# A change to a kernel

A Trainium2 kernel in raw Bass. Each change is traced through the code before it is run; then its result is given, and at the end why.

## The inputs

The reference program's inputs, by name, type and shape:

~~~text
x: float32 [128, 128, 256]
adj: int32 [128, 128, 128]
L0_gnn_weight: float32 [3, 256, 256]
L0_gnn_w_ih: float32 [768, 256]
L0_gnn_w_hh: float32 [768, 256]
L0_gnn_b_ih: float32 [768]
L0_gnn_b_hh: float32 [768]
L1_gnn_W: float32 [256, 256]
L1_gnn_a: float32 [1, 512]
~~~

## The kernel

This version passes the check below. Parts that the changes do not touch are left out, as marked.

~~~python
from contextlib import ExitStack
import concourse.bass as bass
from concourse import mybir
F32 = mybir.dt.float32
F32R = mybir.dt.float32r
F16 = mybir.dt.float16
I32 = mybir.dt.int32
ALU = mybir.AluOpType
ACT = mybir.ActivationFunctionType
AX_X = mybir.AxisListType.X
P = 128
D = 256
KC = D // P
GROUP = 4
T = GROUP * P
LAYERS = 3
GATES = 3 * KC
ALPHA = 0.2
EPS = 1e-5
MASKED = -1e30
HSCALE = 2048.0
STEPS = ("hn0", "r0", "in0", "z0", "hn1", "r1", "in1", "z1")
SIDE = {
    (0, 0): [("residual", 1, 0, -1), ("update", 1, 2, 1, -1)],
    (0, 1): [("first_transpose", 1, 0, 0)],
    (0, 2): [("neighbours", 1, 0, 0, 0)],
    (0, 3): [("residual", 1, 1, -1)],
    (0, 4): [("first_transpose", 1, 1, 0), ("update", 0, 0, 0, 0)],
    (0, 5): [("neighbours", 1, 0, 1, 0)],
    (0, 6): [("att_transpose", 0, 0, -1), ("stats_att", 1, -1)],
    (0, 7): [("att_transpose", 0, 1, -1)],
    (1, 0): [("update", 0, 0, 1, 0), ("apply_att", 1, -1)],
    (1, 1): [("transpose", 0, 1, 0, 0), ("project", 0, 0, -1)],
    (1, 2): [("split_state", 0, 1, 0, 0)],
    (1, 3): [("transpose", 0, 1, 1, 0), ("project", 0, 1, -1)],
    (1, 4): [("update", 1, 0, 0, 0), ("neighbours", 0, 1, 0, 0)],
    (1, 5): [("split_state", 0, 1, 1, 0), ("project", 0, 2, -1)],
    (1, 6): [("neighbours", 0, 1, 1, 0)],
    (1, 7): [("project", 0, 3, -1)],
    (2, 0): [("update", 1, 0, 1, 0), ("att_transpose", 1, 0, -1)],
    (2, 1): [("transpose", 1, 1, 0, 0), ("scores", 0, -1)],
    (2, 2): [("split_state", 1, 1, 0, 0)],
    (2, 3): [("att_transpose", 1, 1, -1), ("softmax", 0, -1)],
    (2, 4): [("update", 0, 1, 0, 0), ("split_state", 1, 1, 1, 0), ("neighbours", 1, 1, 0, 0)],
    (2, 5): [("transpose", 1, 1, 1, 0), ("project", 1, 0, -1)],
    (2, 6): [("probs_transpose", 0, -1)],
    (2, 7): [("neighbours", 1, 1, 1, 0)],
    (3, 0): [("update", 0, 1, 1, 0)],
    (3, 1): [("transpose", 0, 2, 0, 0), ("project", 1, 1, -1)],
    (3, 2): [("split_state", 0, 2, 0, 0)],
    (3, 3): [("transpose", 0, 2, 1, 0), ("project", 1, 2, -1)],
    (3, 4): [("update", 1, 1, 0, 0), ("neighbours", 0, 2, 0, 0)],
    (3, 5): [("split_state", 0, 2, 1, 0), ("project", 1, 3, -1)],
    (3, 6): [("neighbours", 0, 2, 1, 0)],
    (3, 7): [("attend", 0, 0, -1)],
    (4, 0): [("update", 1, 1, 1, 0), ("scores", 1, -1)],
    (4, 1): [("transpose", 1, 2, 0, 0), ("attend", 0, 1, -1)],
    (4, 2): [("split_state", 1, 2, 0, 0), ("softmax", 1, -1)],
    (4, 3): [("transpose", 1, 2, 1, 0), ("stats_gnn", 0, 1)],
    (4, 4): [("update", 0, 2, 0, 0), ("neighbours", 1, 2, 0, 0)],
    (4, 5): [("probs_transpose", 1, -1), ("split_state", 1, 2, 1, 0), ("apply_gnn", 0, 1)],
    (4, 6): [("neighbours", 1, 2, 1, 0), ("split_gnn", 0, 1)],
    (4, 7): [("attend", 1, 0, -1)],
    (5, 0): [("residual", 0, 0, 0), ("update", 0, 2, 1, 0)],
    (5, 1): [("first_transpose", 0, 0, 1), ("attend", 1, 1, -1)],
    (5, 2): [("neighbours", 0, 0, 0, 1), ("stats_gnn", 1, 1)],
    (5, 3): [("residual", 0, 1, 0)],
    (5, 4): [("first_transpose", 0, 1, 1), ("update", 1, 2, 0, 0)],
    (5, 5): [("neighbours", 0, 0, 1, 1), ("stats_att", 0, 0)],
    (5, 6): [("apply_gnn", 1, 1)],
    (5, 7): [("split_gnn", 1, 1), ("apply_att", 0, 0)],
}
SETUP_SIDE = {
    9: [("stats_gnn", 0)],
    17: [("stats_gnn", 1), ("apply_gnn", 0), ("split_gnn", 0)],
    21: [("first_transpose", 0, 0)],
    22: [("neighbours", 0, 0)],
    23: [("first_transpose", 0, 1)],
    24: [("neighbours", 0, 1)],
}
HEAD = [("apply_gnn", 1), ("split_gnn", 1)]
TAIL = [("residual", 1, 0), ("update", 1, 2, 1), ("residual", 1, 1), ("att_transpose", 0, 0), ("stats_att", 1),
        ("att_transpose", 0, 1), ("project", 0, 0), ("project", 0, 1), ("project", 0, 2), ("project", 0, 3),
        ("apply_att", 1), ("scores", 0), ("att_transpose", 1, 0), ("att_transpose", 1, 1), ("softmax", 0),
        ("project", 1, 0), ("project", 1, 1), ("project", 1, 2), ("project", 1, 3),
        ("probs_transpose", 0), ("scores", 1), ("softmax", 1), ("attend", 0, 0), ("attend", 0, 1), ("probs_transpose", 1),
        ("attend", 1, 0), ("attend", 1, 1)]
def per_group(p, a):
    return p * 2 + a + 1
def per_chunk(p, a, c):
    return p * 4 + 2 * a + c + 1
def per_graph(p, a, b):
    return p * 8 + 4 * a + b + 1
def per_gate(p, a, layer, c):
    return p * 12 + 4 * layer + 2 * a + c + 1
def per_later_layer(p, a, layer, c):
    return p * 8 + 4 * (layer - 1) + 2 * a + c + 1
def per_load(p):
    return p * 16 + 16
def wait_reached(engine, semaphore, count):
    if not (isinstance(count, int) and count < 1):
        engine.wait_ge(semaphore, count)
def graph_blocks(nc, x, adj, weight, w_ih, w_hh, b_ih, b_hh, att_w, att_a, out):
    graphs = x.shape[0]
    pairs = graphs // (2 * GROUP)
    assert x.shape[1:] == (P, D) and weight.shape[0] == LAYERS and graphs == pairs * 2 * GROUP
    ctx = ExitStack()
    with ctx:
        def sb(name, shape, dtype):
            return ctx.enter_context(nc.sbuf_tensor(name, shape, dtype))
        def sem(name):
            return ctx.enter_context(nc.semaphore(name))
        ident = sb("ident", [P, P], F32)
        wi_hi = sb("wi_hi", [P, LAYERS, KC, 3 * D], F32R)
        wi_lo = sb("wi_lo", [P, LAYERS, KC, 3 * D], F32R)
        wh_hi = sb("wh_hi", [P, KC, 3 * D], F32R)
        wh_lo = sb("wh_lo", [P, KC, 3 * D], F32R)
        wa_hi = sb("wa_hi", [P, KC, D + 2], F32R)
        wa_lo = sb("wa_lo", [P, KC, D + 2], F32R)
        bih = sb("bih", [P, GATES], F32)
        bhh = sb("bhh", [P, GATES], F32)
        b_rz = sb("b_rz", [P, 4], F32)
        b_hn = sb("b_hn", [P, KC], F32)
        consts = sb("consts", [P, 4, GROUP], F32)
        quarter, per_d, eps, minus_half = (consts[:, i, :] for i in range(4))
        def both(name, shape, dtype):
            return [sb(f"{name}{a}", shape, dtype) for a in range(2)]
# ... lines 128 to 138 left out
        def bank(name):
            return ctx.enter_context(nc.psum_tensor(name, [P, 512], F32))
        nb_bank, t_bank = bank("nb_bank"), bank("t_bank")
        KINDS = ("gnn", "att")
# ... lines 143 to 151 left out
        LN_STEPS = 10
        first_ht_hi_ready, nb_hi_ready = sem("first_ht_hi_ready"), sem("nb_hi_ready")
        first_ht_lo_ready, nb_lo_ready = sem("first_ht_lo_ready"), sem("nb_lo_ready")
        h_lo_ready, x1_ready = sem("h_lo_ready"), sem("x1_ready")
        nb_done, first_t_done = sem("nb_done"), sem("first_t_done")
# ... lines 157 to 159 left out
        def dram_group(view, index):
            return view[bass.ds(index, 1)].rearrange("n t b d -> (n t) b d")
        def exists(p):
            return not isinstance(p, int) or 0 <= p < pairs
        def load_gnn(sp, p, a):
            index = sp.snap(p * 2 + a)
            wait_reached(sp, relu_gnn_ready, per_group(p - 1, a))
            sp.dma_start(x_in[a][:], dram_group(x_v, index)).then_inc(x_in_loaded[a], 16)
            wait_reached(sp, adj_s_ready, per_group(p - 1, a))
            sp.dma_start(adj_in[a][:], dram_group(adj_v, index)).then_inc(adj_in_loaded[a], 16)
        def statistics(kind, source):
            for b in range(GROUP):
                last = nc.vector.bn_stats(stats[kind][:, b, :], source[:, b, :])
            last.then_inc(stats_ready[kind], 1)
        def stats_gnn(dve, p, a):
            dve.wait_ge(x_in_loaded[a], per_load(p))
            wait_reached(dve, ln_step["gnn"], (per_group(p, a) - 1) * LN_STEPS)
            statistics("gnn", x_in[a])
            dve.wait_ge(adj_in_loaded[a], per_load(p))
            wait_reached(dve, nb_done, per_gate(p - 1, a, 2, 1))
            nc.vector.tensor_scalar(adj_s[a][:], adj_in[a][:], 0.0, 1.0 / HSCALE, ALU.not_equal,
                                    ALU.mult).then_inc(adj_s_ready, 1)
        def split_gnn(dve, p, a):
            dve.wait_ge(first_h_hi_ready, per_group(p, a))
            for c in range(KC):
                last = nc.vector.scalar_tensor_tensor(h_lo[a][:, c], relu_gnn[:, :, c * P:(c + 1) * P], HSCALE,
                                                      h_hi[a][:, c], ALU.mult, ALU.subtract)
            last.then_inc(first_h_lo_ready, 1)
        def norm(kind, source, target, ready):
            rstd, shift = ln[kind][7], ln[kind][9]
            for b in range(GROUP):
                last = nc.scalar.activation(target[:, b, :], source[:, b, :], ACT.Relu,
                                            bias=shift[:, b:b + 1], scale=rstd[:, b:b + 1])
            last.then_inc(ready, 1)
        def apply_gnn(act, p, a):
            wait_reached(act, first_t_done, per_chunk(p, a, 0) - 1)
            wait_reached(act, first_h_lo_ready, per_group(p, a) - 1)
            act.wait_ge(ln_step["gnn"], per_group(p, a) * LN_STEPS)
            norm("gnn", x_in[a], relu_gnn, relu_gnn_ready)
            wait_reached(act, nb_done, per_gate(p - 1, a, 2, 1))
            act.wait_ge(relu_gnn_ready, per_group(p, a))
            for c in range(KC):
                last = nc.scalar.activation(h_hi[a][:, c], relu_gnn[:, :, c * P:(c + 1) * P], ACT.Copy,
                                            scale=HSCALE)
            last.then_inc(first_h_hi_ready, 1)
        def norm_factors(pool, kind, p, a, last_read):
            base = (per_group(p, a) - 1) * LN_STEPS
            st = stats[kind]
            total, gap, m2, gap2, gap2_4, m2_d, var, rstd, scaled, shift, var_eps = ln[kind]
            step = ln_step[kind]
            pool.wait_ge(stats_ready[kind], per_group(p, a))
            wait_reached(pool, last_read, per_group(p, a) - 1)
            nc.gpsimd.tensor_tensor(total, st[:, :, 1], st[:, :, 4], ALU.add).then_inc(step, 1)
            nc.gpsimd.tensor_tensor(gap, st[:, :, 1], st[:, :, 4], ALU.subtract).then_inc(step, 1)
            nc.gpsimd.tensor_tensor(m2, st[:, :, 2], st[:, :, 5], ALU.add).then_inc(step, 1)
            pool.wait_ge(step, base + 2)
            nc.gpsimd.tensor_tensor(scaled, total, minus_half, ALU.mult)
            nc.gpsimd.tensor_tensor(gap2, gap, gap, ALU.mult).then_inc(step, 1)
            pool.wait_ge(step, base + 3)
            nc.gpsimd.tensor_tensor(m2_d, m2, per_d, ALU.mult).then_inc(step, 1)
            pool.wait_ge(step, base + 4)
            nc.gpsimd.tensor_tensor(gap2_4, gap2, quarter, ALU.mult).then_inc(step, 1)
            pool.wait_ge(step, base + 6)
            nc.gpsimd.tensor_tensor(var, gap2_4, m2_d, ALU.add).then_inc(step, 1)
            pool.wait_ge(step, base + 7)
            nc.gpsimd.tensor_tensor(var_eps, var, eps, ALU.add).then_inc(step, 1)
            pool.wait_ge(step, base + 8)
            nc.gpsimd.tensor_tensor(rstd, var_eps, minus_half, ALU.pow).then_inc(step, 1)
            pool.wait_ge(step, base + 9)
            nc.gpsimd.tensor_tensor(shift, scaled, rstd, ALU.mult).then_inc(step, 1)
        def products(bank_ap, terms, start=True, stop=True):
            todo = [m for w_hi, w_lo, d_hi, d_lo in terms for m in ((w_hi, d_hi), (w_hi, d_lo), (w_lo, d_hi))]
            for i, (w, d) in enumerate(todo):
                last = nc.tensor.matmul(bank_ap, w, d, start=start and i == 0,
                                        stop=stop and i == len(todo) - 1)
            return last
        def group_transposes(source, blocks):
            for b in range(GROUP):
                last = nc.tensor.transpose(t_bank[:, b * P:(b + 1) * P], blocks(source, b), ident[:])
            return last
        def first_transpose_pe(pe, p, a, c):
            pe.wait_ge(relu_gnn_ready, per_group(p, a))
            wait_reached(pe, first_ht_lo_ready, per_chunk(p, a, c) - 1)
            wait_reached(pe, x1_ready, per_chunk(p - 1, a, c))
            group_transposes(relu_gnn, lambda s, b: s[:, b, c * P:(c + 1) * P]).then_inc(first_t_done, 1)
        def neighbours_pe(pe, p, a, layer, c):
            n = per_gate(p, a, layer, c)
            if layer == 0:
                pe.wait_ge(first_h_lo_ready, per_group(p, a))
                pe.wait_ge(adj_s_ready, per_group(p, a))
            else:
                pe.wait_ge(h_lo_ready, per_later_layer(p, a, layer, c))
            wait_reached(pe, nb_lo_ready, n - 1)
# ... lines 253 to 258 left out
        def first_transpose_act(act, p, a, c):
            act.wait_ge(first_t_done, per_chunk(p, a, c))
            nc.scalar.activation(ht[a][:, c, :], t_bank[:], ACT.Copy)
            nc.scalar.activation(ht_hi[0][a][:, c, :], t_bank[:], ACT.Copy).then_inc(first_ht_hi_ready, 1)
        def neighbours_act(act, p, a, layer, c):
            act.wait_ge(nb_done, per_gate(p, a, layer, c))
            nc.scalar.activation(nb_hi[a][:, c, :], nb_bank[:], ACT.Copy).then_inc(nb_hi_ready, 1)
        def low_part(lo, whole, hi, ready):
            nc.vector.tensor_tensor(lo, whole, hi.bitcast(F32), ALU.subtract).then_inc(ready, 1)
        def first_transpose_dve(dve, p, a, c):
            dve.wait_ge(first_ht_hi_ready, per_chunk(p, a, c))
            low_part(ht_lo[0][a][:, c, :], t_bank[:], ht_hi[0][a][:, c, :], first_ht_lo_ready)
        def neighbours_dve(dve, p, a, layer, c):
            dve.wait_ge(nb_hi_ready, per_gate(p, a, layer, c))
            low_part(nb_lo[a][:, c, :], nb_bank[:], nb_hi[a][:, c, :], nb_lo_ready)
        with ExitStack() as setup:
            def tmp(name, shape, dtype=F32):
                return setup.enter_context(nc.sbuf_tensor(name, shape, dtype))
# ... lines 277 to 285 left out
            banks = [setup.enter_context(nc.psum_tensor(f"setup_bank{i}", [P, 512], F32)) for i in range(4)]
            LOADS = ("ih", "w", "hh", "att", "col", "bih", "bhh")
            loaded = {what: setup.enter_context(nc.semaphore(f"{what}_loaded")) for what in LOADS}
            ident_ready = setup.enter_context(nc.semaphore("ident_ready"))
            bank_full = setup.enter_context(nc.semaphore("bank_full"))
            hi_ready = setup.enter_context(nc.semaphore("hi_ready"))
            bank_read = setup.enter_context(nc.semaphore("bank_read"))
            bias_step = setup.enter_context(nc.semaphore("bias_step"))
            COLS = (slice(0, 2 * D), slice(2 * D, 3 * D))
            HALF = (slice(0, 3 * P), slice(3 * P, 6 * P))
# ... lines 296 to 303 left out
            def setup_order(fill, side):
                for n, (what, where, which) in enumerate(fills):
                    fill(n, what, where, which)
                    for stage, *group in SETUP_SIDE.get(n, ()):
                        if stage in side:
                            side[stage](0, *group)
            def split_target(what, where, which):
                if what == "ih":
                    return ih_hi[:, where, HALF[which]], ih_lo[:, where, HALF[which]], 1.0
                if what == "w":
                    layer, e = where
                    return w_hi[:, layer, e, :], w_lo[:, layer, e, :], 1.0
                if what == "hh":
                    return wh_hi[:, where, COLS[which]], wh_lo[:, where, COLS[which]], (0.5 if which else 1.0)
                if what == "att":
                    return wa_hi[:, where, :], wa_lo[:, where, :], 1.0
                layer, k = where
                return wi_hi[:, layer, k, COLS[which]], wi_lo[:, layer, k, COLS[which]], 1.0
            with nc.Block() as block:
                @block.sync
                def _(sp):
                    sp.dma_start(raw_ih[:], w_ih.rearrange("(c p) e -> p c e", p=P)).then_inc(loaded["ih"], 16)
                    sp.dma_start(raw_w[:], weight.rearrange("l (c p) e -> p l c e", p=P)).then_inc(loaded["w"], 16)
                    load_gnn(sp, 0, 0)
                    sp.dma_start(raw_hh[:], w_hh.rearrange("(c p) e -> p c e", p=P)).then_inc(loaded["hh"], 16)
                    load_gnn(sp, 0, 1)
                    sp.dma_start(raw_att[:], att_w.rearrange("(c p) f -> p c f", p=P)).then_inc(loaded["att"], 16)
                    with nc.allow_non_contiguous_dma(reason="small vectors, once"):
                        sp.dma_start(att_col[:], att_a.rearrange("o (w k p) -> p (o w) k", w=2, p=P)).then_inc(loaded["col"], 16)
                        sp.dma_start(bih[:], b_ih.rearrange("(c p) -> p c", p=P)).then_inc(loaded["bih"], 16)
                        sp.dma_start(bhh[:], b_hh.rearrange("(c p) -> p c", p=P)).then_inc(loaded["bhh"], 16)
                @block.gpsimd
                def _(pool):
                    nc.gpsimd.memset(ident[:], 0.0).then_inc(ident_ready, 1)
                    nc.gpsimd.memset(quarter, 0.25)
                    nc.gpsimd.memset(per_d, 1.0 / D)
                    nc.gpsimd.memset(eps, EPS)
                    nc.gpsimd.memset(minus_half, -0.5).then_inc(ident_ready, 1)
                    pool.wait_ge(ident_ready, 2)
                    nc.gpsimd.affine_select(out=ident[:], in_=ident[:], compare_op=ALU.not_equal, fill=1.0, base=0,
                                            pattern=[[-1, P]], channel_multiplier=1).then_inc(ident_ready, 1)
                    setup_order(lambda *fill: None, {
                        "stats_gnn": lambda p, a: norm_factors(pool, "gnn", p, a, relu_gnn_ready)})
                @block.tensor
                def _(pe):
                    def fill(n, what, where, which):
                        bank = banks[n % 4]
                        if what != "wi":
# ... lines 352 to 354 left out
                        if what == "ih":
                            for j in range(3):
                                last = nc.tensor.transpose(bank[:, j * P:(j + 1) * P],
                                                           raw_ih[:, 3 * which + j, where * P:(where + 1) * P], ident[:])
                        elif what == "w":
                            layer, e = where
# ... lines 361 to 363 left out
                        elif what == "hh":
                            for j in range(4 if which == 0 else 2):
                                last = nc.tensor.transpose(bank[:, j * P:(j + 1) * P],
                                                           raw_hh[:, 4 * which + j, where * P:(where + 1) * P], ident[:])
                        elif what == "att":
                            for j in range(KC):
# ... lines 370 to 372 left out
                            for j in range(KC):
                                last = nc.tensor.matmul(bank[:, D:D + 2], raw_att[:, j, where * P:(where + 1) * P],
                                                        att_col[:, :, j], start=(j == 0), stop=(j == KC - 1))
                        else:
                            layer, k = where
                            cols = COLS[which]
                            pe.wait_ge(bank_read, transposed)
                            last = products(bank[:, 0:cols.stop - cols.start],
# ... lines 381 to 383 left out
                    pe.wait_ge(ident_ready, 3)
                    setup_order(fill, {"first_transpose": lambda *which: first_transpose_pe(pe, *which),
                                       "neighbours": lambda p, a, c: neighbours_pe(pe, p, a, 0, c)})
                @block.scalar
                def _(act):
                    def fill(n, *which):
                        hi, _, scale = split_target(*which)
                        act.wait_ge(bank_full, n + 1)
                        nc.scalar.activation(hi, banks[n % 4][:, 0:hi.shape[-1]], ACT.Copy,
                                             scale=scale).then_inc(hi_ready, 1)
                    setup_order(fill, {"apply_gnn": lambda p, a: apply_gnn(act, p, a),
                                       "first_transpose": lambda *which: first_transpose_act(act, *which),
                                       "neighbours": lambda p, a, c: neighbours_act(act, p, a, 0, c)})
                @block.vector
                def _(dve):
                    def fill(n, *which):
                        hi, lo, scale = split_target(*which)
                        dve.wait_ge(hi_ready, n + 1)
                        nc.vector.scalar_tensor_tensor(lo, banks[n % 4][:, 0:lo.shape[-1]], scale, hi.bitcast(F32),
                                                       ALU.mult, ALU.subtract).then_inc(bank_read, 1)
                    setup_order(fill, {"stats_gnn": lambda p, a: stats_gnn(dve, p, a),
                                       "split_gnn": lambda p, a: split_gnn(dve, p, a),
                                       "first_transpose": lambda *which: first_transpose_dve(dve, *which),
                                       "neighbours": lambda p, a, c: neighbours_dve(dve, p, a, 0, c)})
                    for what in ("bih", "bhh"):
# ... lines 409 to 430 left out
        pt_hi = sb("pt_hi", [P, GROUP, P], F32R)
        pt_lo = sb("pt_lo", [P, GROUP, P], F32R)
        row_max = sb("row_max", [P, GROUP], F32)
        minus_max = sb("minus_max", [P, GROUP], F32)
        row_sum = sb("row_sum", [P, GROUP], F32)
        row_inv = sb("row_inv", [P, GROUP], F32)
        hn_bank, r_bank, in_bank, z_bank = bank("hn_bank"), bank("r_bank"), bank("in_bank"), bank("z_bank")
        w_bank, s_bank = bank("w_bank"), bank("s_bank")
        def project_bank(p, b):
            return (w_bank, hn_bank, r_bank, in_bank)[b] if isinstance(p, int) and p == pairs - 1 else w_bank
        def attend_bank(p, half):
            return (z_bank, nb_bank)[half] if isinstance(p, int) and p == pairs - 1 else w_bank
        x_res_loaded = [sem(f"x_res_loaded{a}") for a in range(2)]
        adj_att_loaded = [sem(f"adj_att_loaded{a}") for a in range(2)]
        out_stored = [sem(f"out_stored{a}") for a in range(2)]
        hn_done, r_done, in_done, z_done = sem("hn_done"), sem("r_done"), sem("in_done"), sem("z_done")
        t_done, res_t_done, att_t_done = sem("t_done"), sem("res_t_done"), sem("att_t_done")
        wh_done, s2_done, probs_t_done, attend_done = (sem("wh_done"), sem("s2_done"), sem("probs_t_done"),
                                                       sem("attend_done"))
        hn_ready, tanh_r_ready, n_ready, tanh_z_ready = (sem("hn_ready"), sem("tanh_r_ready"), sem("n_ready"),
                                                         sem("tanh_z_ready"))
        ht_hi_ready = sem("ht_hi_ready")
        h_hi_ready = sem("h_hi_ready")
        relu_att_ready = sem("relu_att_ready")
        ut_hi_ready, wh_hi_ready, prob_ready, pt_hi_ready = (sem("ut_hi_ready"), sem("wh_hi_ready"),
                                                             sem("prob_ready"), sem("pt_hi_ready"))
        rn_ready, n_pre_ready, diff_ready, zdiff_ready, h_ready = (sem("rn_ready"), sem("n_pre_ready"),
                                                                   sem("diff_ready"), sem("zdiff_ready"),
                                                                   sem("h_ready"))
        ht_lo_ready = sem("ht_lo_ready")
        ut_lo_ready, wh_lo_ready, pt_lo_ready = sem("ut_lo_ready"), sem("wh_lo_ready"), sem("pt_lo_ready")
        mask_ready, sum_ready, leaky_ready, masked_ready, max_ready, minus_max_ready = (
            sem("mask_ready"), sem("sum_ready"), sem("leaky_ready"), sem("masked_ready"), sem("max_ready"),
            sem("minus_max_ready"))
        inv_ready, row_scale_ready, out_ready = sem("inv_ready"), sem("row_scale_ready"), sem("out_ready")
        def slots(p, gate, side):
            for slot in range(2 * LAYERS):
                for step in range(len(STEPS)):
                    gate(p, slot % 2, slot // 2, STEPS[step][:-1], step // 4)
                    for stage, *which, offset in SIDE.get((slot, step), ()):
                        if stage in side and exists(p + offset):
                            side[stage](p + offset, *which)
        def all_pairs(engine, gate, side):
            for stage, *which in HEAD:
                if stage in side:
                    side[stage](0, *which)
            slots(0, gate, side)
            with engine.Fori(1, pairs - 1) as p:
                slots(p, gate, side)
            slots(pairs - 1, gate, side)
            for stage, *which in TAIL:
                if stage in side:
                    side[stage](pairs - 1, *which)
        with nc.Block() as block:
            @block.sync
            def _(sp):
                def store(p, a):
                    index = sp.snap(p * 2 + a)
                    sp.wait_ge(out_ready, per_chunk(p, a, 1))
                    sp.dma_start(dram_group(out_v, index), x_res[a][:]).then_inc(out_stored[a], 16)
                def load_att(p, a):
                    index = sp.snap(p * 2 + a)
                    wait_reached(sp, out_stored[a], per_load(p - 1))
                    sp.dma_start(x_res[a][:], dram_group(x_v, index)).then_inc(x_res_loaded[a], 16)
                    wait_reached(sp, mask_ready, per_group(p - 1, a))
                    sp.dma_start(adj_att[a][:], dram_group(adj_v, index)).then_inc(adj_att_loaded[a], 16)
                def pair(p):
                    for a in range(2):
                        if exists(p + 1):
                            load_gnn(sp, p + 1, a)
                    for a in range(2):
                        if exists(p - 1):
                            store(p - 1, a)
                        load_att(p, a)
                pair(0)
                with sp.Fori(1, pairs - 1) as p:
                    pair(p)
                pair(pairs - 1)
                for a in range(2):
# ... lines 510 to 513 left out
            def _(pe):
                def gate(p, a, layer, name, c):
                    n = per_gate(p, a, layer, c)
                    row = {"hn": 4, "r": 0, "in": 4, "z": 2}[name] + c
                    cols = slice(row * P, (row + 1) * P)
                    from_h = [(wh_hi[:, k, cols], wh_lo[:, k, cols], ht_hi[layer % 2][a][:, k, :],
                               ht_lo[layer % 2][a][:, k, :]) for k in range(KC)]
                    from_nb = [(wi_hi[:, layer, k, cols], wi_lo[:, layer, k, cols], nb_hi[a][:, k, :],
                                nb_lo[a][:, k, :]) for k in range(KC)]
                    if name == "hn":
                        if c == 0 and layer == 0:
                            pe.wait_ge(first_ht_lo_ready, per_chunk(p, a, 1))
                        elif c == 0:
                            pe.wait_ge(ht_lo_ready, per_later_layer(p, a, layer, 1))
                        wait_reached(pe, hn_ready, n - 1)
                        products(hn_bank[:], from_h).then_inc(hn_done, 1)
                    elif name == "r":
                        wait_reached(pe, tanh_r_ready, n - 1)
                        products(r_bank[:], from_h, stop=False)
                        if c == 0:
                            pe.wait_ge(nb_lo_ready, per_gate(p, a, layer, 1))
                        products(r_bank[:], from_nb, start=False).then_inc(r_done, 1)
                    elif name == "in":
                        wait_reached(pe, n_pre_ready, n - 1)
                        products(in_bank[:], from_nb).then_inc(in_done, 1)
                    else:
                        wait_reached(pe, tanh_z_ready, n - 1)
                        products(z_bank[:], from_h + from_nb).then_inc(z_done, 1)
                def columns_of(source, b):
                    return source[:, b * P:(b + 1) * P]
                def transpose(p, a, layer, c):
                    pe.wait_ge(h_ready, per_gate(p, a, layer - 1, c))
                    wait_reached(pe, h_lo_ready, per_later_layer(p, a, layer, c) - 1)
                    if layer == 1 and a == 0 and c == 0:
                        pe.wait_ge(first_ht_lo_ready, per_chunk(p, 1, 1))
                    if layer == 1 and (a, c) != (0, 1):
                        before = {(0, 0): (0, 1), (1, 0): (1, 0), (1, 1): (1, 1)}[a, c]
                        wait_reached(pe, ut_lo_ready, per_chunk(p - 1, *before))
                    group_transposes(ht[a][:, c, :], columns_of).then_inc(t_done, 1)
                def residual(p, a, c):
                    pe.wait_ge(h_ready, per_gate(p, a, LAYERS - 1, c))
                    wait_reached(pe, x1_ready, per_chunk(p, a, c) - 1)
                    if a == 0 and c == 0:
                        pe.wait_ge(h_lo_ready, per_later_layer(p, 1, 2, 1))
                    if exists(p + 1) and (a, c) != (0, 0):
                        before = (0, 0) if a == 0 else ((0, 1) if c == 0 else (1, 0))
                        pe.wait_ge(first_ht_lo_ready, per_chunk(p + 1, *before))
                    group_transposes(ht[a][:, c, :], columns_of).then_inc(res_t_done, 1)
                def att_transpose(p, a, c):
                    pe.wait_ge(relu_att_ready, per_group(p, a))
                    wait_reached(pe, ut_lo_ready, per_chunk(p, a, c) - 1)
                    if a == 0 and c == 0:
                        pe.wait_ge(x1_ready, per_chunk(p, 1, 1))
                        if exists(p + 1):
                            pe.wait_ge(first_ht_lo_ready, per_chunk(p + 1, 1, 1))
                    if a == 1 and exists(p + 1):
                        before = (0, 1) if c == 0 else (1, 0)
                        pe.wait_ge(h_lo_ready, per_later_layer(p + 1, before[0], 1, before[1]))
                    group_transposes(relu_att, lambda s, b: s[:, b, c * P:(c + 1) * P]).then_inc(att_t_done, 1)
                def project(p, a, b):
                    n = per_graph(p, a, b)
                    pe.wait_ge(ut_lo_ready, per_chunk(p, a, 1))
                    last_pair = project_bank(p, 1) is not w_bank
                    wait_reached(pe, wh_lo_ready, n - 4 if last_pair else n - 1)
                    if a == 0 and b == 0:
                        wait_reached(pe, out_ready, per_chunk(p - 1, 1, 1))
                    if last_pair and a == 0 and b == 0:
                        pe.wait_ge(hn_ready, per_gate(p, 1, LAYERS - 1, 1))
                        pe.wait_ge(tanh_r_ready, per_gate(p, 1, LAYERS - 1, 1))
                        pe.wait_ge(n_pre_ready, per_gate(p, 1, LAYERS - 1, 1))
                    nodes = slice(b * P, (b + 1) * P)
                    products(project_bank(p, b)[:, 0:D + 2],
                             [(ut_hi[:, k, nodes], ut_lo[:, k, nodes], wa_hi[:, k, :], wa_lo[:, k, :])
                              for k in range(KC)]).then_inc(wh_done, 1)
                def scores(p, a):
                    pe.wait_ge(wh_lo_ready, per_graph(p, a, GROUP - 1))
                    wait_reached(pe, pt_lo_ready, per_group(p, a) - 1)
                    for b in range(GROUP):
                        last = nc.tensor.transpose(s_bank[:, b * P:(b + 1) * P],
                                                   s12[a][:, b, 1:2].broadcast_to([P, P]), ident[:])
                    last.then_inc(s2_done, 1)
                def probs_transpose(p, a):
                    pe.wait_ge(prob_ready, per_group(p, a))
                    for b in range(GROUP):
                        last = nc.tensor.transpose(s_bank[:, b * P:(b + 1) * P], prob[:, b, :], ident[:])
                    last.then_inc(probs_t_done, 1)
                def attend(p, a, half):
                    n = per_chunk(p, a, half)
                    pe.wait_ge(pt_lo_ready, per_group(p, a))
                    pe.wait_ge(wh_lo_ready, per_graph(p, a, GROUP - 1))
                    last_pair = attend_bank(p, half) is not w_bank
                    if last_pair and a == 0:
                        pe.wait_ge(tanh_z_ready, per_gate(p, 1, LAYERS - 1, 1))
                        pe.wait_ge(nb_lo_ready, per_gate(p, 1, LAYERS - 1, 1))
                    else:
                        wait_reached(pe, out_ready, n - 2 if last_pair else n - 1)
                    if a == 0 and half == 0:
                        pe.wait_ge(wh_lo_ready, per_graph(p, 1, GROUP - 1))
                    for i in range(2):
                        b = 2 * half + i
                        last = products(attend_bank(p, half)[:, i * D:(i + 1) * D],
                                        [(pt_hi[:, b, :], pt_lo[:, b, :], wh_out_hi[a][:, b, :], wh_out_lo[a][:, b, :])])
                    last.then_inc(attend_done, 1)
                all_pairs(pe, gate, {
                    "first_transpose": lambda *which: first_transpose_pe(pe, *which), "transpose": transpose, "residual": residual,
                    "att_transpose": att_transpose, "neighbours": lambda *which: neighbours_pe(pe, *which),
                    "project": project, "scores": scores, "probs_transpose": probs_transpose, "attend": attend})
            @block.scalar
            def _(act):
                def gate(p, a, layer, name, c):
                    n = per_gate(p, a, layer, c)
                    if name == "hn":
                        act.wait_ge(hn_done, n)
                        wait_reached(act, rn_ready, n - 2)
                        nc.scalar.activation(hn_b[c][:], hn_bank[:], ACT.Identity,
                                             bias=b_hn[:, c:c + 1]).then_inc(hn_ready, 1)
                    elif name == "r":
                        act.wait_ge(r_done, n)
                        wait_reached(act, rn_ready, n - 2)
                        nc.scalar.activation(tanh_r[c][:], r_bank[:], ACT.Tanh, bias=b_rz[:, c:c + 1],
                                             scale=0.5).then_inc(tanh_r_ready, 1)
                    elif name == "z":
                        act.wait_ge(n_pre_ready, n)
                        wait_reached(act, h_ready, n - 2)
                        nc.scalar.activation(n_out[c][:], n_pre[c][:], ACT.Tanh,
                                             bias=bih[:, 4 + c:5 + c]).then_inc(n_ready, 1)
                        act.wait_ge(z_done, n)
                        wait_reached(act, zdiff_ready, n - 2)
                        nc.scalar.activation(tanh_z[c][:], z_bank[:], ACT.Tanh, bias=b_rz[:, 2 + c:3 + c],
                                             scale=0.5).then_inc(tanh_z_ready, 1)
                def split_state(p, a, layer, c):
                    act.wait_ge(h_ready, per_gate(p, a, layer - 1, c))
                    nc.scalar.activation(ht_hi[layer % 2][a][:, c, :], ht[a][:, c, :],
                                         ACT.Copy).then_inc(ht_hi_ready, 1)
                def apply_att(p, a):
                    wait_reached(act, att_t_done, per_chunk(p, a, 0) - 1)
                    act.wait_ge(ln_step["att"], per_group(p, a) * LN_STEPS)
                    norm("att", x_res[a], relu_att, relu_att_ready)
                def transpose(p, a, layer, c):
                    act.wait_ge(t_done, per_later_layer(p, a, layer, c))
                    nc.scalar.activation(h_hi[a][:, c].rearrange("p b t -> p (b t)"), t_bank[:], ACT.Copy,
                                         scale=HSCALE).then_inc(h_hi_ready, 1)
                def att_transpose(p, a, c):
                    act.wait_ge(att_t_done, per_chunk(p, a, c))
                    wait_reached(act, wh_done, per_graph(p, a, 0) - 1)
                    nc.scalar.activation(ut_hi[:, c, :], t_bank[:], ACT.Copy).then_inc(ut_hi_ready, 1)
                def project(p, a, b):
                    act.wait_ge(wh_done, per_graph(p, a, b))
                    nc.scalar.activation(wh_out_hi[a][:, b, :], project_bank(p, b)[:, 0:D], ACT.Copy).then_inc(wh_hi_ready, 1)
                def softmax(p, a):
                    act.wait_ge(minus_max_ready, per_group(p, a))
                    wait_reached(act, probs_t_done, per_group(p, a) - 1)
                    for b in range(GROUP):
                        last = nc.scalar.activation(prob[:, b, :], score[:, b, :], ACT.Exp,
                                                    bias=minus_max[:, b:b + 1], accum_out=row_sum[:, b:b + 1])
                    last.then_inc(prob_ready, 1)
                def probs_transpose(p, a):
                    act.wait_ge(probs_t_done, per_group(p, a))
                    nc.scalar.activation(pt_hi[:].rearrange("p b t -> p (b t)"), s_bank[:],
                                         ACT.Copy).then_inc(pt_hi_ready, 1)
                all_pairs(act, gate, {
                    "apply_gnn": lambda p, a: apply_gnn(act, p, a), "apply_att": apply_att, "split_state": split_state,
                    "first_transpose": lambda *which: first_transpose_act(act, *which), "transpose": transpose,
                    "att_transpose": att_transpose, "neighbours": lambda *which: neighbours_act(act, *which),
                    "project": project, "softmax": softmax,
                    "probs_transpose": probs_transpose})
            @block.vector
            def _(dve):
                def gate(p, a, layer, name, c):
                    n = per_gate(p, a, layer, c)
                    if name == "r":
                        dve.wait_ge(hn_ready, n)
                        dve.wait_ge(tanh_r_ready, n)
                        wait_reached(dve, n_ready, n - 2)
                        nc.vector.scalar_tensor_tensor(n_pre[c][:], tanh_r[c][:], 1.0, hn_b[c][:], ALU.add,
                                                       ALU.mult).then_inc(rn_ready, 1)
                    elif name == "in":
                        dve.wait_ge(rn_ready, n)
                        dve.wait_ge(in_done, n)
                        nc.vector.tensor_tensor(n_pre[c][:], n_pre[c][:], in_bank[:], ALU.add).then_inc(n_pre_ready, 1)
                def update(p, a, layer, c):
                    n = per_gate(p, a, layer, c)
                    dve.wait_ge(n_ready, n)
                    wait_reached(dve, h_ready, n - 2)
                    nc.vector.tensor_tensor(diff[c][:], ht[a][:, c, :], n_out[c][:], ALU.subtract).then_inc(diff_ready, 1)
                    dve.wait_ge(diff_ready, n)
                    dve.wait_ge(tanh_z_ready, n)
                    nc.vector.scalar_tensor_tensor(diff[c][:], tanh_z[c][:], 1.0, diff[c][:], ALU.add,
                                                   ALU.mult).then_inc(zdiff_ready, 1)
                    dve.wait_ge(zdiff_ready, n)
                    nc.vector.scalar_tensor_tensor(ht[a][:, c, :], diff[c][:], 0.5, n_out[c][:], ALU.mult,
                                                   ALU.add).then_inc(h_ready, 1)
                def split_state(p, a, layer, c):
                    q = layer % 2
                    dve.wait_ge(ht_hi_ready, per_later_layer(p, a, layer, c))
                    low_part(ht_lo[q][a][:, c, :], ht[a][:, c, :], ht_hi[q][a][:, c, :], ht_lo_ready)
                def stats_att(p, a):
                    dve.wait_ge(x1_ready, per_chunk(p, a, 1))
                    wait_reached(dve, ln_step["att"], (per_group(p, a) - 1) * LN_STEPS)
                    statistics("att", x_res[a])
                def transpose(p, a, layer, c):
                    dve.wait_ge(h_hi_ready, per_later_layer(p, a, layer, c))
                    nc.vector.scalar_tensor_tensor(h_lo[a][:, c].rearrange("p b t -> p (b t)"), t_bank[:], HSCALE,
                                                   h_hi[a][:, c].rearrange("p b t -> p (b t)"), ALU.mult,
                                                   ALU.subtract).then_inc(h_lo_ready, 1)
                def residual(p, a, c):
                    dve.wait_ge(x_res_loaded[a], per_load(p))
                    dve.wait_ge(res_t_done, per_chunk(p, a, c))
                    part = x_res[a][:, :, c * P:(c + 1) * P]
                    nc.vector.tensor_tensor(part, part, t_bank[:].rearrange("p (b t) -> p b t", b=GROUP),
                                            ALU.add).then_inc(x1_ready, 1)
                def att_transpose(p, a, c):
                    dve.wait_ge(ut_hi_ready, per_chunk(p, a, c))
                    low_part(ut_lo[:, c, :], t_bank[:], ut_hi[:, c, :], ut_lo_ready)
                def project(p, a, b):
                    dve.wait_ge(wh_hi_ready, per_graph(p, a, b))
                    nc.vector.tensor_copy(s12[a][:, b, :], project_bank(p, b)[:, D:D + 2])
                    low_part(wh_out_lo[a][:, b, :], project_bank(p, b)[:, 0:D], wh_out_hi[a][:, b, :], wh_lo_ready)
                def scores(p, a):
                    n = per_group(p, a)
                    dve.wait_ge(adj_att_loaded[a], per_load(p))
# ... lines 735 to 751 left out
                    nc.vector.tensor_scalar(minus_max[:], row_max[:], -1.0, None, ALU.mult).then_inc(minus_max_ready, 1)
                def probs_transpose(p, a):
                    n = per_group(p, a)
                    dve.wait_ge(prob_ready, n)
                    nc.vector.reciprocal(row_inv[:], row_sum[:]).then_inc(inv_ready, 1)
                    dve.wait_ge(inv_ready, n)
                    nc.vector.scalar_tensor_tensor(row_scale[a][:], row_max[:], 0.5 * MASKED, row_inv[:], ALU.is_gt,
                                                   ALU.mult).then_inc(row_scale_ready, 1)
                    dve.wait_ge(pt_hi_ready, n)
                    low_part(pt_lo[:].rearrange("p b t -> p (b t)"), s_bank[:],
                             pt_hi[:].rearrange("p b t -> p (b t)"), pt_lo_ready)
                def attend(p, a, half):
                    dve.wait_ge(attend_done, per_chunk(p, a, half))
                    dve.wait_ge(row_scale_ready, per_group(p, a))
                    for i in range(2):
                        b = 2 * half + i
                        last = nc.vector.scalar_tensor_tensor(x_res[a][:, b, :], attend_bank(p, half)[:, i * D:(i + 1) * D],
                                                              row_scale[a][:, b:b + 1], x_res[a][:, b, :], ALU.mult,
                                                              ALU.add)
                    last.then_inc(out_ready, 1)
                all_pairs(dve, gate, {
                    "stats_gnn": lambda p, a: stats_gnn(dve, p, a), "split_gnn": lambda p, a: split_gnn(dve, p, a),
                    "stats_att": stats_att,
                    "update": update, "split_state": split_state,
                    "first_transpose": lambda *which: first_transpose_dve(dve, *which),
                    "transpose": transpose, "residual": residual, "att_transpose": att_transpose,
                    "neighbours": lambda *which: neighbours_dve(dve, *which), "project": project, "scores": scores,
                    "probs_transpose": probs_transpose, "attend": attend})
            @block.gpsimd
            def _(pool):
                all_pairs(pool, lambda *step: None, {
                    "stats_gnn": lambda p, a: norm_factors(pool, "gnn", p, a, relu_gnn_ready),
                    "stats_att": lambda p, a: norm_factors(pool, "att", p, a, relu_att_ready)})
_INS = ["x", "adj", "L0_gnn_weight", "L0_gnn_w_ih", "L0_gnn_w_hh", "L0_gnn_b_ih", "L0_gnn_b_hh", "L1_gnn_W",
        "L1_gnn_a"]
def kernel(**inputs):
# ... lines 788 to 793 left out
    for name in _INS:
        a = _np.ascontiguousarray(inputs[name])
        arrays[f"in_{name}_dram"] = a
        args.append(nc.dram_tensor(f"in_{name}_dram", a.shape, _mybir.dt.from_np(a.dtype), kind="ExternalInput").ap())
    out = nc.dram_tensor("out_dram", inputs["x"].shape, _mybir.dt.float32, kind="ExternalOutput").ap()
# ... lines 799 to 802 left out
~~~

## The check

Each version is built for the chip and then run in the instruction-level simulator with its race detector on. The run must end, and the outputs must be finite and agree with the reference within bounds. A version can fail by a data race, a semaphore race, a deadlock, NaN or inf, wrong values, a read of memory that it has not written, or a refusal by the build. The simulator fills memory that was never written with NaN and refuses most reads of bytes that still belong to an earlier tile.

## Change 1, to the kernel above

~~~diff
--- before.py
+++ after.py
@@ -79,12 +79,19 @@
     24: [("neighbours", 0, 1)],
 }
 HEAD = [("apply_gnn", 1), ("split_gnn", 1)]
-TAIL = [("residual", 1, 0), ("update", 1, 2, 1), ("residual", 1, 1), ("att_transpose", 0, 0), ("stats_att", 1),
-        ("att_transpose", 0, 1), ("project", 0, 0), ("project", 0, 1), ("project", 0, 2), ("project", 0, 3),
-        ("apply_att", 1), ("scores", 0), ("att_transpose", 1, 0), ("att_transpose", 1, 1), ("softmax", 0),
-        ("project", 1, 0), ("project", 1, 1), ("project", 1, 2), ("project", 1, 3),
-        ("probs_transpose", 0), ("scores", 1), ("softmax", 1), ("attend", 0, 0), ("attend", 0, 1), ("probs_transpose", 1),
-        ("attend", 1, 0), ("attend", 1, 1)]
+LAST_SLOT_SIDE = {
+    (5, 0): [("residual", 0, 0, 0), ("update", 0, 2, 1, 0)],
+    (5, 1): [("attend", 1, 1, -1)],
+    (5, 2): [("residual", 0, 1, 0), ("stats_att", 0, 0)],
+    (5, 4): [("update", 1, 2, 0, 0), ("apply_att", 0, 0)],
+    (5, 6): [("att_transpose", 0, 0, 0)],
+    (5, 7): [("att_transpose", 0, 1, 0)],
+}
+TAIL = [("update", 1, 2, 1), ("residual", 1, 0), ("project", 0, 0), ("project", 0, 1), ("project", 0, 2),
+        ("residual", 1, 1), ("stats_att", 1), ("project", 0, 3), ("scores", 0), ("apply_att", 1), ("softmax", 0),
+        ("att_transpose", 1, 0), ("probs_transpose", 0), ("att_transpose", 1, 1), ("attend", 0, 0),
+        ("attend", 0, 1), ("project", 1, 0), ("project", 1, 1), ("project", 1, 2), ("project", 1, 3),
+        ("scores", 1), ("softmax", 1), ("probs_transpose", 1), ("attend", 1, 0), ("attend", 1, 1)]
 def per_group(p, a):
     return p * 2 + a + 1
 def per_chunk(p, a, c):
@@ -467,7 +474,8 @@
             for slot in range(2 * LAYERS):
                 for step in range(len(STEPS)):
                     gate(p, slot % 2, slot // 2, STEPS[step][:-1], step // 4)
-                    for stage, *which, offset in SIDE.get((slot, step), ()):
+                    last_slot = slot == 2 * LAYERS - 1 and not exists(p + 1)
+                    for stage, *which, offset in (LAST_SLOT_SIDE if last_slot else SIDE).get((slot, step), ()):
                         if stage in side and exists(p + offset):
                             side[stage](p + offset, *which)
         def all_pairs(engine, gate, side):
@@ -555,6 +563,8 @@
                     wait_reached(pe, x1_ready, per_chunk(p, a, c) - 1)
                     if a == 0 and c == 0:
                         pe.wait_ge(h_lo_ready, per_later_layer(p, 1, 2, 1))
+                    if a == 1 and c == 0 and not exists(p + 1):
+                        pe.wait_ge(ut_lo_ready, per_chunk(p, 0, 1))
                     if exists(p + 1) and (a, c) != (0, 0):
                         before = (0, 0) if a == 0 else ((0, 1) if c == 0 else (1, 0))
                         pe.wait_ge(first_ht_lo_ready, per_chunk(p + 1, *before))
@@ -562,10 +572,9 @@
                 def att_transpose(p, a, c):
                     pe.wait_ge(relu_att_ready, per_group(p, a))
                     wait_reached(pe, ut_lo_ready, per_chunk(p, a, c) - 1)
-                    if a == 0 and c == 0:
+                    if a == 0 and c == 0 and exists(p + 1):
                         pe.wait_ge(x1_ready, per_chunk(p, 1, 1))
-                        if exists(p + 1):
-                            pe.wait_ge(first_ht_lo_ready, per_chunk(p + 1, 1, 1))
+                        pe.wait_ge(first_ht_lo_ready, per_chunk(p + 1, 1, 1))
                     if a == 1 and exists(p + 1):
                         before = (0, 1) if c == 0 else (1, 0)
                         pe.wait_ge(h_lo_ready, per_later_layer(p + 1, before[0], 1, before[1]))
@@ -607,7 +616,7 @@
                         pe.wait_ge(nb_lo_ready, per_gate(p, 1, LAYERS - 1, 1))
                     else:
                         wait_reached(pe, out_ready, n - 2 if last_pair else n - 1)
-                    if a == 0 and half == 0:
+                    if a == 0 and half == 0 and not last_pair:
                         pe.wait_ge(wh_lo_ready, per_graph(p, 1, GROUP - 1))
                     for i in range(2):
                         b = 2 * half + i
~~~

### Trace

1. Hunks in order.
 - Tables: `LAST_SLOT_SIDE` is new and `TAIL` is reordered. They touch t_bank, relu_att, stats["att"], ut_hi/ut_lo, x_res and the att projection and softmax chains.
 - `slots`: slot 5 uses the new table when `not exists(p + 1)`.
 - PE `residual`: for (1,0) of the last pair, a new wait `ut_lo_ready, per_chunk(p, 0, 1)`.
 - PE `att_transpose`: the (0,0) wait on x1_ready `per_chunk(p, 1, 1)` is dropped for the last pair.
 - PE `attend`: the a=0, half=0 wait `wh_lo_ready, per_graph(p, 1, GROUP - 1)` is dropped for the last pair.
 - No new buffer, shape or instruction type appears.

2. Who takes the new table? `exists` returns True for a non-int, so a Fori trip uses SIDE. For pair 0 with more pairs, `exists(1)` is True. Only p = pairs-1 (call it L) differs. Its old slot-5 entries with offset 1 were skipped anyway by `exists(p + offset)`. Every offset 0 and -1 entry must reappear: residual(0,0), update(0,2,1), attend(1,1,-1), residual(0,1), update(1,2,0), stats_att(0) and apply_att(0) all do. The two att_transpose(0,·) entries move out of TAIL. TAIL holds every other former entry once.

3. Counter order. h_ready counts 12L+9 to 12L+12 come from (4,4), (5,0), (5,4) and TAIL's first entry, still ascending. x1_ready and res_t_done go 4L+1 to 4L+4 through residual 00, 01, 10, 11. att_t_done, ut_hi_ready and ut_lo_ready go 00, 01, 10, 11. wh_done goes 8L+1 to 8L+8. Each is incremented by one engine in that order, so a count still names one event.

4. residual(0,1) at (5,2). PE waits h_ready 12L+10, produced by DVE at (5,0); that update needs n_ready from the ACT z1 gate of slot 4. PE also waits x1_ready 4L+1, so t_bank was read. DVE runs gate in0 and then the residual; PE issued in0 before its residual. No cycle.

5. stats_att(0) at (5,2) and apply_att(0) at (5,4). DVE waits x1_ready 4L+2 and ln_step["att"] 20L, the end of the previous Pool chain, which runs from (0,6). Pool waits stats_ready and relu_att_ready 2L; the latter comes from apply_att(1,-1) at (1,0). ACT at (5,4) does hn1, then waits att_t_done 4L and ln_step (2L+1)*10. relu_att's former reader is finished at att_t_done 4L. update(1,2,0) on DVE needs n_ready from ACT step 3, which is ahead of this wait.

6. att_transpose(0,0) at (5,6): with x1_ready dropped, who frees t_bank? The last writer was residual(0,1), read by DVE at x1_ready 4L+2. PE waits `relu_att_ready, per_group(p, a)` = 2L+1, which follows ln_step, which follows stats_ready, which follows the DVE wait `x1_ready, per_chunk(p, a, 1)` in stats_att. That chain orders the DVE read before the new PE write. The dropped count 4L+4 concerned residual(1,1), now later.

7. The rest of slot 5. ACT at (5,6) waits att_t_done 4L+1 and wh_done 8L; project(1,3,-1) ran at (3,5), so ut_hi is free. DVE reads t_bank after ut_hi_ready. At (5,7) PE first does z1 (tanh_z_ready from z0), then att_transpose(0,1) waits ut_lo_ready 4L+1. ACT does its z gate with h_ready 12L+10 and z_done, then copies. DVE follows with ut_lo_ready 4L+2. No engine waits on something queued behind itself.

8. TAIL start. DVE update waits n_ready and tanh_z_ready 12L+12, both from ACT (5,7). PE residual(1,0) waits h_ready 12L+11, x1_ready 4L+2 and the new ut_lo_ready 4L+2. The new wait puts t_bank's write after the DVE read for att_transpose(0,1), and DVE itself waited for ACT's copy. For residual(1,0,-1) in slot 0, `exists(p + 1)` is True, so its old waits remain. x_res[1] is loaded after store(L-1,1), whose out_ready 4L comes from attend at (5,1).

9. project(0,0..3). Are hn_bank, r_bank and in_bank free? PE (0,0) waits hn_ready, tanh_r_ready and n_pre_ready at 12L+12, covering those readers. w_bank's former reader finishes at out_ready 4L, also waited. residual(1,1) lies between projects on PE, ACT and DVE alike; it needs h_ready 12L+12 and x1_ready 4L+3, both earlier in DVE's queue.

10. apply_att(1) against relu_att: ACT waits att_t_done 4L+2, after both group-0 transposes. Its factors need stats_att(1), earlier in DVE's queue than project(0,3), and Pool waits relu_att_ready 2L+1 before overwriting the factors. softmax(0) on ACT follows and waits on DVE scores(0). Part of scores is left out; its place before softmax is kept.

11. att_transpose(1,0): the t_bank write follows relu_att_ready 2L+2, which stems from x1_ready 4L+4. ACT's ut_hi overwrite waits wh_done 8L+4, and project(0,3) precedes it on PE. The relevant queue orders are:
 - PE: scores 0, att_transpose 10, probs_transpose 0, att_transpose 11, attend 00, attend 01, project 1.
 - ACT: apply_att 1, softmax 0, att_transpose 10, probs_transpose 0, att_transpose 11, project 1.
 - DVE: scores 0, att_transpose 10, probs_transpose 0, att_transpose 11, attend 00, attend 01, project 1.
 Producers precede consumers across all three.

12. attend(0,0) now runs before project(1). Keeping the removed wait on wh_lo_ready 8L+8 would have closed a cycle. Did it protect a bank? In pair L the targets are `(z_bank, nb_bank)[half]`, disjoint from the project banks. z_bank waits tanh_z_ready 12L+12, and nb_bank waits nb_lo_ready 12L+12. The Trainium skill's PSUM page makes a two-engine hit on one bank and quadrant an error; different banks are clean. wh_out_hi[0] is covered by wh_lo_ready 8L+4, and pt by pt_lo_ready 2L+1. For pair L-1 the bank is w_bank, `last_pair` is False and the wait stays.

13. x_res[0] is rewritten by attend(0): the ACT norm that read it finished before relu_att_ready 2L+1, which PE awaited before attend_done.

14. Group 1. project(1,b) waits ut_lo_ready 4L+4 and wh_lo_ready 8L+1+b, so each bank's group-0 reader is done. scores(1) waits wh_lo_ready 8L+8 and pt_lo_ready 2L+1, so s_bank is free. probs_transpose(1) follows attend(0,·) in PE order; the TensorE page says matmuls complete in program order, so ACT's pt_hi write after probs_t_done is safe. row_sum is rewritten only after minus_max of group 1, which follows DVE's reciprocal and its inv_ready wait. attend(1,half) waits out_ready 4L+1+half, freeing z_bank and nb_bank.

15. Weighing: no cycle, no miscounted semaphore and no unordered access was found. The riskiest access is the t_bank write of att_transpose(0,0) in slot 5 without an explicit x1_ready wait; `pe.wait_ge(relu_att_ready, per_group(p, a))` closes it through the statistics chain. Left-out lines of scores and the declarations remain unseen, including any sharing of buffers. The forecast is a pass.

Verdict before the run: it passes the check (chance of passing: 88 in 100).

### Result

The version passed the check.

## Why change 1 passed

A near version deadlocked:

~~~text
DeadlockException: Deadlock detected!
simulate(): machine quiescent with 9 timeline(s) still parked — deadlock:
  Core 0: DVE waits for SP, SP waits for DVE.
  The program has branches, so an instruction said to be still to come may never run.
  Core 0: DVE is stuck at I-5458 (EventSemaphore, just before kernel.py:731): x_res_loaded1 (Sem133) is 240 and must be >= 256. SP I-621 (DMACopy, kernel.py:501) would add 16, but comes 1 instruction after I-619, where SP is stuck.
[cut]
~~~

From that version to this one:

~~~diff
--- before.py
+++ after.py
@@ -82,4 +82,5 @@
 LAST_SLOT_SIDE = {
     (5, 0): [("residual", 0, 0, 0), ("update", 0, 2, 1, 0)],
+    (5, 1): [("attend", 1, 1, -1)],
     (5, 2): [("residual", 0, 1, 0), ("stats_att", 0, 0)],
     (5, 4): [("update", 1, 2, 0, 0), ("apply_att", 0, 0)],
@@ -616,5 +617,5 @@
                     else:
                         wait_reached(pe, out_ready, n - 2 if last_pair else n - 1)
-                    if a == 0 and half == 0:
+                    if a == 0 and half == 0 and not last_pair:
                         pe.wait_ge(wh_lo_ready, per_graph(p, 1, GROUP - 1))
                     for i in range(2):
~~~

`LAST_SLOT_SIDE` replaces all of slot 5 for the last pair, so the easiest break is a dropped entry that belongs to the previous pair. `(5, 1): [("attend", 1, 1, -1)],` keeps that one. SP's `store` waits `sp.wait_ge(out_ready, per_chunk(p, a, 1))` before `load_att` refills `x_res[1]`, and DVE's `residual` needs that load.

The near version's message fits. Its 256 is `per_load(15)`, so the stalled pair is 15, by inference the last. 240 means that pairs 0 to 14 were loaded. Without the entry `out_ready` stops at 59, while the store of pair 14 needs 60. SP's stop at I-619 is likely that wait: the message does not name its semaphore. DVE waits for SP, and SP for an increment that DVE cannot reach: the stage that should give it is missing, and the later `attend` stages that also raise `out_ready` are queued behind DVE's own stop.

The second differing line, `and not last_pair`, matters too. `TAIL` now puts `attend` 0,0 before `project` 1 on PE. The old wait would need `wh_lo_ready` 128, which follows those later projects, so PE would block itself. That stall alone was not run. The wait is not needed there, because `(z_bank, nb_bank)[half]` is not a project bank.

The earlier transposes stay ordered on t_bank through `relu_att_ready` and the added `ut_lo_ready` wait. The deciding rule, that a wait needs a reachable increment, comes from the code and the message.

On a chip. No chip run of this version is shown, and a pass in the simulator leaves that open.

The trace in hindsight. The forecast was right, on the real grounds. Step 2 decided it by listing `attend(1,1,-1)` among the entries that must reappear. Step 8 tied that entry to `out_ready` 4L and the `x_res[1]` load, and step 12 saw that the removed wait would close a cycle.

Step 9 is false where it says "residual(1,1) lies between projects on PE, ACT and DVE alike": the ACT stage table has no `residual`, so it lies there on PE and DVE only.

Steps 10 and 14 touch `scores`, whose lines are partly left out. The pass settles that doubt and the unseen declarations for the simulator only.

To carry over. When a special last iteration replaces a schedule table, check that each entry for the previous iteration survives, and follow its semaphore through store and reload. When stages are reordered on one engine, check that no kept wait needs an increment that now follows it in that queue.
